# A change to a kernel

A Trainium2 kernel in raw Bass. Each change is traced through the code before it is run; then its result is given, and at the end why.

## The inputs

From the reference program:

~~~python
kernel_name = 'mk_early_fusion_embed_d1_tok_img256_r4_ad0d34'
~~~

The reference program's inputs, by name, type and shape:

~~~text
x: float32 [8, 64, 128, 128]
x_txt: int32 [8, 77]
itok_BS_0_4999: int32 [8, 77]
fside_BS_outcomes: float32 [8, 77]
fside_BS_delta_ts: float32 [8, 77]
L0_tok_W_q: float32 [64, 64]
L0_tok_W_k: float32 [64, 64]
L0_tok_W_v: float32 [64, 64]
L0_tok_W_o1: float32 [64, 16]
L0_tok_b_o1: float32 [16]
L0_tok_ln_g: float32 [16]
L0_tok_ln_b: float32 [16]
L0_tok_W_o2: float32 [16, 16]
L0_tok_b_o2: float32 [16]
L0_txt_h_qa: float32 [5000, 64]
L0_txt_h_v: float32 [2000, 64]
L0_txt_h_r: float32 [1250, 64]
L0_txt_E_type_w: float32 [3, 16]
L0_txt_W_o: float32 [1]
L0_txt_W_delta: float32 [1]
L0_txt_W_proj_w: float32 [64, 82]
L0_txt_W_proj_b: float32 [64]
L0_txt_ln_gamma: float32 [64]
L0_txt_ln_beta: float32 [64]
L0_attn_Wk: float32 [64, 64]
L0_attn_Wq: float32 [64, 64]
L0_attn_Wv: float32 [64, 64]
L0_attn_Wlr: float32 [64, 1]
L0_attn_blr: float32 [1]
L0_attn_Ws: float32 [2, 64, 64]
L0_attn_bs: float32 [2, 64]
L0_ffn_router_w1: float32 [64, 32]
L0_ffn_router_b1: float32 [32]
L0_ffn_router_w2: float32 [32, 6]
L0_ffn_router_b2: float32 [6]
L0_ffn_expert_w1: float32 [6, 64, 64]
L0_ffn_expert_b1: float32 [6, 64]
L0_ffn_expert_w2: float32 [6, 64, 64]
L0_ffn_expert_b2: float32 [6, 64]
L0_ffn_expert_w3: float32 [6, 64, 64]
L0_ffn_expert_b3: float32 [6, 64]
~~~

## The kernel

This version passes the check below. Parts that the changes do not touch are left out, as marked.

~~~python
from contextlib import ExitStack
import concourse.bass as bass
import numpy as np
from concourse import mybir
F32 = mybir.dt.float32
BF16 = mybir.dt.bfloat16
I32 = mybir.dt.int32
U32 = mybir.dt.uint32
ALU = mybir.AluOpType
ACT = mybir.ActivationFunctionType
AX = mybir.AxisListType.X
P = 128
IMAGES, C, H, W = 8, 64, 128, 128
# ... lines 14 to 19 left out
SLOTS = IMAGES + 1
GROUP = 3
COLS = CHUNKS * C
PAIRS = CHUNKS // 2
# ... lines 24 to 28 left out
EXPERTS = 6
RH = 32
EPAIRS = EXPERTS // 2
LR, WD, MAX_ALR = 0.001, 0.01, 0.1
LN_EPS = 1e-5
RING = 4
ROUT = 2 * EXPERTS
PRIME = 8
GELU_C, GELU_A = 0.7978845608028654, 0.044715
ROUND = 8388608.0
# ... lines 39 to 45 stand in the diff
        ("txtw", C), ("txtg", C), ("txtb", C), ("txts", 2),
        ("outc", TXT_CHUNKS), ("dt", TXT_CHUNKS)]
def columns(entries):
    at, where = 0, {}
    for name, n in entries:
        where[name] = (at, n)
        at += n
    return where, at
def build(nc, x_pairs, x_ref, early, late, txt_idx, txt_table, type_table, out):
    with ExitStack() as ctx:
        def sb(name, shape, dt=F32):
            return ctx.enter_context(nc.sbuf_tensor(name, shape, dt))
# ... lines 58 to 60 left out
        def sem(name):
            if name not in sems:
                sems[name] = ctx.enter_context(nc.semaphore(name))
            return sems[name]
        w_early = sb("w_early", [P, columns(EARLY)[1]])
        w_late = sb("w_late", [P, columns(LATE)[1]])
        def par(name, rows=P):
            tile, entries = (w_early, EARLY) if name in dict(EARLY) else (w_late, LATE)
            at, n = columns(entries)[0][name]
            return tile[0:rows, at:at + n]
# ... lines 71 to 103 left out
        ho = sb("ho", [P, C])
        h_all = sb("h_all", [P, SLOTS + 1, COLS])
        q_all = sb("q_all", [P, SLOTS, COLS])
# ... lines 107 to 112 stand in the diff
        grad2 = sb("grad2", [P, 258])
        gpar = sb("gpar", [P, 2 * C + 2])
        gtmp = sb("gtmp", [P, 2 * C + 2])
        npar = sb("npar", [P, 2 * C + 2])
        junk = sb("junk", [P, COLS])
        nw = sb("nw", [P, 2, 128])
        hnb = sb("hnb", [P, 2])
        hb = sb("hb", [P, 3])
# ... lines 121 to 142 left out
        b_kv = ctx.enter_context(nc.psum_tensor("b_kv", [P, 2 * COLS], F32))
        b_k = b_kv[:, 0:COLS]
        b_v = [b_kv[:, COLS:2 * COLS], bank("b_v1")]
        b_w = bank("b_w")
        b_aux = [bank("b_aux0"), bank("b_aux1"), bank("b_aux2")]
# ... lines 148 to 153 left out
        gathered_last = [sem(f"gathered_last{j}") for j in range(PAIRS)]
# ... lines 155 to 161 left out
        s_dve, s_act = sem("s_dve"), sem("s_act")
        def made(name):
            return sem("made_" + name)
        def read(name):
            return sem("read_" + name)
        AUX = ["grad", "qf", "off1", "qry", "u", "og", "k0", "off2", "z1", "v", "z2", "lr", "q", "hq", "k1t", "dk", "dz2t", "dz1t"]
        AUX_Q = [n for n in AUX if n in ("qf", "qry", "off1", "og", "off2")]
        AUX_B = ["grad", "u", "z1", "k0", "z2", "v", "lr", "q", "hq", "k1t", "dk", "dz2t", "dz1t"]
        bank_of = {n: b_aux[k % 3] for k, n in enumerate(AUX)}
# ... lines 171 to 237 left out
        CAUX = [x for t in sorted(PE_ROUNDS) for part in PE_ROUNDS[t] for x in part]
# ... lines 239 to 244 left out
            return same[-1] if same else None
        l1_made, e1_done, l2_made, l3_made = sem("l1_made"), sem("e1_done"), [sem("l2a_made"), sem("l2b_made")], sem("l3_made")
        l3_half = sem("l3_half")
# ... lines 248 to 253 stand in the diff
                                                                              "rout_done"))
        cmade = lambda n: sem(f"made_c_{n}")
        cread = lambda n: sem(f"read_c_{n}")
        TH = [T[n] for n in ("sg1", "sg2", "lr", "s1", "s2", "d2")]
        ZB = [T[n] for n in ("k1", "dp", "dz2", "res", "dz1", "sq")]
        SI = [T[n] for n in ("u", "k0", "uT", "d1", "k1t", "dz2t")]
# ... lines 260 to 266 left out
        def phase3_sync(sp):
# ... lines 268 to 270 left out
            for t in range(UNITS):
# ... lines 272 to 276 left out
                for b in range(2):
                    rows = slice(b * EXPERTS + 2 * p, b * EXPERTS + 2 * p + 2)
                    sp.dma_start(shares[b * C:(b + 1) * C, t % SHARES, :, :],
                                 rout_out[s, rows, :].unsqueeze(0).broadcast_to([C, 2, COLS])
                                 ).then_inc(shares_in[t % SHARES], 16)
                if p == EPAIRS - 1 and s > 0:
# ... lines 283 to 297 stand in the diff
                if op is not None:
                    pe.wait_ge(u2_done if op[0] == "rb" else cread(op[0]), op[1] + 1)
            def c1(name, s):
                n = s + 1
                at = CAUX.index((name, s))
                wait_read(last_in(place[(name, s)], CAUX[:at]))
                dst = cbank[(name, s)]
                if name == "z1":
# ... lines 306 to 311 stand in the diff
                    last = pe.matmul(dst[:, :], par("centre"), h_of(s), start=True, stop=True)
                elif name == "va":
                    pe.wait_ge(square_done, n)
                    for j in range(PAIRS):
# ... lines 316 to 361 left out
            def eb3(s):
                after(pe, y_done, s - 1)
                pe.wait_ge(cread("r3"), s + 1)
                pe.matmul(y_bank[s % 2][:, :], par("eb3", ROUT), routT[:, s % GROUP, :], start=True, stop=False,
                          skip_group_check=True).then_inc(sem("eb3_made"), 1)
# ... lines 367 to 386 left out
            for t in range(ROUNDS):
# ... lines 388 to 398 left out
                if t >= 4:
                    l3(t - 4, 1)
# ... lines 401 to 407 stand in the diff
                    z, layer = ("z1", 0) if name == "g1" else ("z2", 1)
                    act.wait_ge(cmade(z), n)
                    if layer == 0:
                        after(act, u2_done, n - SETS)
                    act.activation(TH[s % SETS][:, :], cbank[(z, s)][:, :], ACT.Tanh, bias=hnb[:, layer:layer + 1], scale=0.5)
                    act.activation(ZB[s % SETS][:, :], cbank[(z, s)][:, :], ACT.Identity, bias=hnb[:, layer:layer + 1],
                                   scale=0.5).then_inc(cread(z), 1)
# ... lines 415 to 417 left out
                if name == "uc":
                    copy(q_of(s), cbank[("ce", s)][:, :]).then_inc(cread("ce"), 1)
# ... lines 420 to 424 left out
                if name == "rt":
# ... lines 426 to 428 left out
                    copy(routT[:, s % GROUP, :], cbank[("r3", s)][0:ROUT, :]).then_inc(cread("r3"), 1)
# ... lines 430 to 443 left out
            for t in range(ROUNDS):
                c1_part(t, 0)
                for x in (1, 0):
                    if 1 <= t <= UNITS:
# ... lines 448 to 450 left out
                        act.activation(e2[:, u % 3, x, :], e2_bank[x][:, :], ACT.Relu,
                                       bias=par("eb2")[:, e:e + 1]).then_inc(e2_done[x], 1)
                    if x == 1 and t < UNITS:
                        act.wait_ge(l1_made, t + 1)
                        for y in range(2):
                            after(act, l2_made[y], t - 1)
# ... lines 457 to 490 stand in the diff
                th, zb, si = TH[s % SETS], ZB[s % SETS], SI[s % SETS]
                if name in ("s1", "s2"):
                    dve.wait_ge(cread("z1" if name == "s1" else "z2"), n)
                    if name == "s2":
# ... lines 495 to 643 left out
        def _(pe):
            ident = par("ident")
            def transpose4(dst, src, width=128):
                for j in range(PAIRS):
                    last = pe.transpose(dst[:, j * 128:(j + 1) * 128], src[:, j * width:j * width + 128], ident)
                return last
# ... lines 650 to 656 left out
                def mm(dst, lhsT, rhs, **kw):
                    return pe.matmul(dst, lhsT, rhs, start=True, stop=True, **kw)
# ... lines 659 to 682 left out
            def mlp_stage(name, order, now, before):
                def mm(w, src):
                    return pe.matmul(dst[:, :], w, src[:, :], start=True, stop=True)
# ... lines 686 to 688 left out
                    pe.wait_ge(sem("normed"), now("n"))
# ... lines 690 to 707 left out
                elif name == "hq":
                    tokens, turn = (T["sq"], par("unscale")) if order is AUX else (h_all[:, SLOTS, :], ident)
                    pe.matmul(dst[:, :], par("mq"), T["uT"][:, :], start=True, stop=False, skip_group_check=True)
                    for j in range(PAIRS):
                        cols = slice(j * 128, (j + 1) * 128)
                        last = pe.matmul(dst[:, cols], tokens[:, cols], turn, start=False, stop=(j == PAIRS - 1),
                                         skip_group_check=True)
                elif name == "k1t":
                    for j in range(PAIRS):
                        cols = slice(j * 128, (j + 1) * 128)
# ... lines 718 to 720 left out
                elif name == "dk":
                    pe.wait_ge(sem("dz2_done"), now("dz2"))
# ... lines 723 to 725 left out
                elif name == "dz1t":
                    pe.wait_ge(sem("dz1_done"), now("dz1"))
                    last = transpose4(dst, T["dz1"])
                last.then_inc(made(name), 1)
            def gradients(n, order, now, before):
                bank_free("grad", order, now, before)
                dst = bank_of["grad"]
                pe.wait_ge(read("dz2t"), n)
                for j in range(PAIRS):
                    cols = slice(j * 128, (j + 1) * 128)
                    pe.matmul(dst[:, 0:128], T["k1t"][:, cols], T["dz2t"][:, cols], start=(j == 0),
                              stop=(j == PAIRS - 1))
                pe.wait_ge(read("dz1t"), n)
                for j in range(PAIRS):
                    cols = slice(j * 128, (j + 1) * 128)
                    last = pe.matmul(dst[:, 128:256], T["u"][:, cols], T["dz1t"][:, cols], start=(j == 0),
                                     stop=(j == PAIRS - 1))
                last.then_inc(made("grad"), 1)
            lng_at = columns(EARLY)[0]["lng"][0]
            def keep_busy(n):
                for _ in range(n):
                    pe.matmul(b_smp[:, 0:256], ident, w_early[:, lng_at:lng_at + 256], start=True, stop=True)
            pe.wait_ge(params_in, 16)
            first = lambda name: PRIME + 1
            keep_busy(4)
            for name in AUX_Q:
# ... lines 752 to 754 left out
                points_stage(name, AUX_Q, first, None)
            pe.wait_ge(late_in, 16)
            points_stage("qry", AUX_Q, first, None)
            pe.wait_ge(sem("txt_cat_done"), 1)
            pe.wait_ge(txt_gathered, 32 * TXT_CHUNKS)
            pe.wait_ge(read("og"), PRIME + 1)
            pe.wait_ge(read("off2"), PRIME + 1)
# ... lines 762 to 768 stand in the diff
            last.then_inc(made("txt_t"), 1)
            pe.wait_ge(read("txt_t"), 1)
            for j in range(TXT_CHUNKS):
                last = pe.matmul(b_aux[0][:, j * C:(j + 1) * C], T["s1" if j == 4 else "k1"][0:CAT, (j % 4) * 128:(j % 4) * 128 + 128],
                                 par("txtw", CAT), start=True, stop=True)
            last.then_inc(made("txt_p"), 1)
            pe.wait_ge(read("txt_p"), 1)
            pe.wait_ge(read("mkw1"), 1)
            with pe.Fori(0, IMAGES) as i:
# ... lines 778 to 784 left out
                def sum_corners(c):
                    pe.wait_ge(smp_copied, i * CHUNKS + (PRIME + c))
                    for j in range(PAIRS):
                        pe.wait_ge(weighed, i * (PAIRS * CHUNKS) + (2 * PRIME + PAIRS * c + j + 1))
                        for k in range(4):
                            last = pe.matmul(b_smp[:, j * 128:(j + 1) * 128],
                                             gathw[:, c % 2, k, j * 128:(j + 1) * 128], ident,
                                             is_transpose=True, start=(k == 0), stop=(k == 3))
                    last.then_inc(summed, 1)
                def keys_values(c):
# ... lines 795 to 797 left out
                    for j in range(PAIRS):
                        cols = slice(j * 128, (j + 1) * 128)
# ... lines 800 to 806 left out
                for r in range(CHUNKS):
# ... lines 808 to 810 left out
                    if r == 0:
                        gradients(i + PRIME, AUX, now, before)
                    for name in EARLIER.get(r, []):
                        (points_stage if name in AUX_Q else mlp_stage)(name, AUX, now, before)
                    keys_values(r)
                    for name in LATER.get(r, []):
                        (points_stage if name in AUX_Q else mlp_stage)(name, AUX, now, before)
            last_now = lambda name: PRIME + IMAGES + 1
# ... lines 819 to 828 stand in the diff
            chain = [0]
            def link(ins):
                chain[0] += 1
                ins.then_inc(s_act, 1)
                act.wait_ge(s_act, chain[0])
            def copy(dst, src):
                return act.activation(dst, src, ACT.Identity)
# ... lines 836 to 838 left out
            def moved(dst, name, now):
                act.wait_ge(made(name), now(name))
                copy(dst, bank_of[name][:, 0:dst.shape[1]]).then_inc(read(name), 1)
            def squares(slot_ap, now):
                act.wait_ge(sem("mean_done"), now("m"))
                act.sem_inc(sem("squares_started"), 1)
                for c in range(CHUNKS):
                    ins = act.activation(junk[:, c * C:(c + 1) * C], slot_ap[:, c * C:(c + 1) * C], ACT.Square,
                                         bias=stat[:, 1, c:c + 1], accum_out=var[:, 0, c:c + 1])
                ins.then_inc(sem("var_done"), 1)
            def means(slot_ap, n):
                act.wait_ge(attended, n)
                act.sem_inc(sem("means_started"), 1)
                for c in range(CHUNKS):
                    ins = act.activation(T["sq"][:, c * C:(c + 1) * C], slot_ap[:, c * C:(c + 1) * C], ACT.Copy,
                                         scale=-1.0 / C, accum_out=stat[:, 1, c:c + 1])
                ins.then_inc(sem("mean_done"), 1)
            def normalise(dst, src, n):
                act.wait_ge(sem("rstd_done"), n)
                act.sem_inc(sem("normalise_started"), 1)
                for c in range(CHUNKS):
                    ins = act.activation(dst[:, c * C:(c + 1) * C], src[:, c * C:(c + 1) * C], ACT.Identity,
                                         bias=stat[:, 3, c:c + 1], scale=rstd[:, 0, c:c + 1])
                ins.then_inc(sem("normed"), 1)
            def mlp_part(part, now, slot_ap, q_ap, hq_ap):
                if part == "means":
                    means(slot_ap, now("attended"))
                if part == "squares":
                    squares(slot_ap, now)
                if part == "normalise":
                    act.wait_ge(made("grad"), now("grad"))
                    normalise(T["u"], slot_ap, now("rstd"))
                if part == "sg1":
                    act.wait_ge(made("z1"), now("z1"))
                    sigmoid(T["sg1"][:, :], bank_of["z1"][:, :], hb[:, 0:1]).then_inc(sem("sg1_done"), 1)
                if part == "sg2":
                    act.wait_ge(made("z2"), now("z2"))
                    sigmoid(T["sg2"][:, :], bank_of["z2"][:, :], hb[:, 1:2]).then_inc(sem("sg2_done"), 1)
                if part == "lr":
                    act.wait_ge(made("lr"), now("lr"))
                    act.activation(T["lr"][:, :], bank_of["lr"][:, :], ACT.Tanh, bias=hb[:, 2:3], scale=0.5
                                   ).then_inc(read("lr"), 1)
                if part == "q":
                    act.wait_ge(made("q"), now("q"))
                    copy(q_ap, bank_of["q"][:, :]).then_inc(read("q"), 1)
                if part == "hq":
                    act.wait_ge(made("hq"), now("hq"))
                    copy(hq_ap, bank_of["hq"][:, :]).then_inc(read("hq"), 1)
                if part == "u":
                    moved(T["uT"][:, :], "u", now)
                if part == "bias_sums":
                    act.activation(T["d1"][:, :], T["dz1"][:, :], ACT.Copy, accum_out=bias_sums[:, 0:1])
                    act.activation(T["d2"][:, :], T["dz2"][:, :], ACT.Copy, accum_out=bias_sums[:, 1:2]
                                   ).then_inc(sem("bias_summed"), 1)
                if part in ("k0", "k1t", "dz2t", "dz1t"):
                    moved(T[part][:, :], part, now)
            def points_part(part, now):
# ... lines 896 to 899 left out
                if part == "square":
                    act.wait_ge(sem("hidden_done"), now("a"))
                    act.activation(ot[:, :], oh[:, :], ACT.Square, scale=GELU_A ** 0.5).then_inc(sem("gelu_square"), 1)
                if part == "gelu":
                    act.wait_ge(sem("gelu_arg"), now("a"))
                    act.activation(otanh[:, :], ot[:, :], ACT.Tanh, scale=GELU_C).then_inc(sem("gelu_tanh"), 1)
                if part == "og":
                    moved(ogT[:, :], "og", now)
            first = lambda name: PRIME + 1
            act.wait_ge(sem("ones_set"), 1)
            act.activation(otanh[:, 0:1], ones[:, :], ACT.Tanh)
            act.wait_ge(params_in, 16)
            for part in ("qf", "square", "gelu", "og", "qry"):
                points_part(part, first)
# ... lines 914 to 920 stand in the diff
            act.wait_ge(late_in, 16)
            link(act.activation(hb[:, 0:2], par("par")[:, 2 * C:2 * C + 2], ACT.Copy, scale=0.5))
            link(act.activation(hb[:, 2:3], par("blr"), ACT.Copy, scale=0.5))
            with act.Fori(0, IMAGES) as i:
# ... lines 925 to 940 left out
                for r in range(CHUNKS):
# ... lines 942 to 944 left out
                    copy(smpT[:, r % 2, :], b_smp[:, :]).then_inc(smp_copied, 1)
# ... lines 946 to 949 left out
                    if r == 0:
                        act.wait_ge(read("qry"), i + (PRIME + 1))
                        copy(qry[:, :], qry_next[:, :]).then_inc(qry_moved, 1)
                    parts(LATER.get(r, []))
                    if r == 7:
                        act.activation(par("lossw"), par("lossw"), ACT.Copy, bias=MAX_ALR / C, scale=0.0
                                       ).then_inc(sem("lossw_set"), 1)
            act.sem_clear(s_act)
# ... lines 958 to 969 stand in the diff
            steps = [0]
            def step(ins):
                steps[0] += 1
                ins.then_inc(s_dve, 1)
                return steps[0]
            def sync():
                dve.wait_ge(s_dve, steps[0])
            def link(ins):
                step(ins)
                sync()
            def bc(ap, n):
                return ap.unsqueeze(len(ap.shape)).broadcast_to(list(ap.shape) + [n])
            def chunked(ap):
                return ap.rearrange("p (n c) -> p n c", n=CHUNKS)
            def rsqrt_of(*tiles, first=True, newtons=3):
# ... lines 985 to 1004 left out
            def points_round(r, now, tokens):
                if r == 2:
                    hv = oh[:, :].rearrange("p (n k) -> p n k", n=CHUNKS)
                    tv = ot[:, :].rearrange("p (n k) -> p n k", n=CHUNKS)
                    dve.wait_ge(made("off1"), now("off1"))
                    dve.tensor_tensor(oh[:, :], bank_of["off1"][:, 0:128], par("bo1"), ALU.add).then_inc(read("off1"), 1)
# ... lines 1011 to 1029 left out
                if r == 4:
                    pv = px[:, :, :].rearrange("p n a -> p (n a)")
                    cv = corner[:, :, :].rearrange("p n a -> p (n a)")
                    dve.wait_ge(made("off2"), now("off2"))
# ... lines 1034 to 1053 left out
            def rows_live(half, now):
                cols = slice(half * 32, half * 32 + 32)
                dve.tensor_scalar(row[:, cols], row_next[:, cols], row_base[:, 0:1], None, ALU.add
                                  ).then_inc((rows_a, rows_b)[half], 1)
            def add_bias_sums(n):
                dve.wait_ge(sem("bias_summed"), n)
                step(dve.tensor_tensor(grad[:, 256:258], grad[:, 256:258], bias_sums[:, :], ALU.add))
            def add_grads(n):
                dve.wait_ge(made("grad"), n)
                dve.wait_ge(read("grad"), n - 1)
                dve.tensor_tensor(grad[:, 0:256], grad[:, 0:256], bank_of["grad"][:, 0:256], ALU.add
                                  ).then_inc(read("grad"), 1)
            def mlp_round(r, now, slot_ap):
                if r == 5:
                    dve.wait_ge(sem("sg1_done"), now("z1"))
                    dve.scalar_tensor_tensor(T["s1"][:, :], bank_of["z1"][:, :], par("par")[:, 2 * C:2 * C + 1],
                                             T["sg1"][:, :], ALU.add, ALU.mult).then_inc(read("z1"), 1)
                    dve.wait_ge(read("z1"), now("z1"))
                    link(dve.scalar_tensor_tensor(T["d1"][:, :], T["s1"][:, :], 1.0, T["sg1"][:, :],
# ... lines 1073 to 1079 stand in the diff
                    dve.scalar_tensor_tensor(T["s2"][:, :], bank_of["z2"][:, :], par("par")[:, 2 * C + 1:2 * C + 2],
                                             T["sg2"][:, :], ALU.add, ALU.mult).then_inc(read("z2"), 1)
                    dve.wait_ge(read("z2"), now("z2"))
                    dve.wait_ge(read("v"), now("v"))
                    step(dve.scalar_tensor_tensor(T["d2"][:, :], T["s2"][:, :], 1.0, T["sg2"][:, :],
                                                  ALU.subtract, ALU.mult))
                    step(dve.tensor_tensor(T["res"][:, :], T["res"][:, :], T["s2"][:, :], ALU.add))
                    dve.wait_ge(read("lr"), now("lr"))
                    step(dve.scalar_tensor_tensor(T["dp"][:, :], T["lr"][:, :], 1.0, par("lossw"), ALU.add, ALU.mult))
                    sync()
                    step(dve.tensor_tensor(T["d2"][:, :], T["s2"][:, :], T["d2"][:, :], ALU.subtract))
                    step(dve.tensor_tensor(T["dp"][:, :], T["dp"][:, :], T["res"][:, :], ALU.mult))
                    sync()
                    dve.tensor_tensor(T["dz2"][:, :], T["dp"][:, :], T["d2"][:, :], ALU.mult).then_inc(sem("dz2_done"), 1)
                if r == 7:
                    dve.wait_ge(made("dk"), now("dk"))
                    dve.tensor_tensor(T["dp"][:, :], T["dp"][:, :], bank_of["dk"][:, :], ALU.add
                                      ).then_inc(read("dk"), 1)
                    dve.wait_ge(read("dk"), now("dk"))
                    dve.tensor_tensor(T["dz1"][:, :], T["dp"][:, :], T["d1"][:, :], ALU.mult).then_inc(sem("dz1_done"), 1)
# ... lines 1100 to 1134 left out
            first = lambda name: PRIME + 1
# ... lines 1136 to 1152 left out
            dve.sem_inc(sem("weights_ready"), 1)
# ... lines 1154 to 1162 left out
            for tile in (T["dz2"], T["dz1"], T["u"], b_k, b_v[0], b_v[1]):
# ... lines 1164 to 1169 left out
            points_round("shares", first, None)
            dve.wait_ge(rows_b, PRIME + 1)
            link(dve.tensor_scalar(row_base[:, :], row_base[:, :], float(H * W), None, ALU.add))
            step(dve.tensor_copy(wts[:, :, :].rearrange("p n k -> p (n k)"),
                                 wts_next[:, :, :, :].rearrange("p n a b -> p (n a b)")))
            for tile in (qry, h_all[:, 1, :]):
# ... lines 1176 to 1182 stand in the diff
            dve.memset(txt_cat[:, :, CAT - 1:CAT], 1.0).then_inc(sem("txt_cat_done"), 1)
            nt = TXT_CHUNKS
            tx = T["res"][:, 0:nt * C].rearrange("p (n c) -> p n c", n=nt)
            ty = T["sq"][:, 0:nt * C].rearrange("p (n c) -> p n c", n=nt)
            proj = b_aux[0][:, 0:nt * C].rearrange("p (n c) -> p n c", n=nt)
            dve.wait_ge(made("txt_p"), 1)
            link(dve.tensor_reduce(stat[:, 0, 0:nt], proj, AX, ALU.add))
            link(dve.tensor_scalar(stat[:, 1, 0:nt], stat[:, 0, 0:nt], -1.0 / C, None, ALU.mult))
            dve.tensor_tensor(tx, proj, bc(stat[:, 1, 0:nt], C), ALU.add).then_inc(read("txt_p"), 1)
# ... lines 1192 to 1200 left out
            with dve.Fori(0, IMAGES) as i:
# ... lines 1202 to 1222 left out
                for r in range(CHUNKS):
# ... lines 1224 to 1232 left out
                    if r == 0:
                        dve.wait_ge(ref_in, i * 16 + 32)
                        dve.wait_ge(made("qf"), i + (PRIME + 1))
# ... lines 1236 to 1244 left out
                    if r == 7:
# ... lines 1246 to 1251 left out
                        mlp_round(r, now, slot(i))
                sync()
            dve.sem_clear(s_dve)
            steps[0] = 0
# ... lines 1256 to 1277 stand in the diff
    for m in ms:
        out[r:r + m.shape[0], c:c + m.shape[1]] = m
        r, c = r + m.shape[0], c + m.shape[1]
    return out
def kernel(**inputs):
# ... lines 1283 to 1287 left out
    mem = {k[8:]: v for k, v in a.items() if k.startswith("L0_attn_")}
    ffn = {k[7:]: v for k, v in a.items() if k.startswith("L0_ffn_")}
    def rows(v, n=P):
        return np.broadcast_to(v.reshape(1, -1), (n, v.size))
    def pack(entries, parts):
        where, total = columns(entries)
        out = np.zeros((P, total), np.float32)
        for name, m in parts.items():
            at, n = where[name]
# ... lines 1297 to 1312 left out
    eye = np.eye(P, dtype=np.float32)
    early = pack(EARLY, {
        "ident": eye, "wo1": blocks([tok["W_o1"]] * 2), "wo2": blocks([tok["W_o2"]] * CHUNKS),
        "bo1": rows(np.tile(tok["b_o1"], CHUNKS)), "lng": rows(np.tile(tok["ln_g"], CHUNKS)),
        "lnb": rows(np.tile(tok["ln_b"], CHUNKS)), "bo2": rows(np.tile(tok["b_o2"], CHUNKS)),
# ... lines 1318 to 1324 left out
    lossw = np.broadcast_to(live, (2, C, COLS)).reshape(P, COLS) * np.float32(MAX_ALR / C)
    half = np.kron(np.eye(2), np.ones((C, C)))
# ... lines 1327 to 1332 left out
    w1, w2, w3 = ffn["expert_w1"], ffn["expert_w2"], ffn["expert_w3"]
    col = lambda v: v.reshape(-1, 1)
    late = pack(LATE, {
        "wq2": blocks([tok["W_q"].T] * 2), "wk2": blocks([tok["W_k"].T] * 2), "wv2": blocks([tok["W_v"].T] * 2),
        "mk": blocks([mem["Wk"]] * 2), "mv": blocks([mem["Wv"]] * 2), "mq": blocks([mem["Wq"]] * 2),
        "mlr": blocks([np.broadcast_to(mem["Wlr"], (C, C))] * 2),
# ... lines 1339 to 1346 stand in the diff
        "ew1": np.tile(np.concatenate([w1[e] for e in experts], axis=1), (2, 1)),
        "eb1": ffn["expert_b1"].reshape(EPAIRS, P).T,
        "ew2": np.concatenate([w2[2 * p:2 * p + 2].reshape(P, C) for p in pairs], axis=1),
# ... lines 1350 to 1373 left out
    return np.concatenate([image, text], axis=1)
~~~

## The check

Each version is built for the chip and then run in the instruction-level simulator with its race detector on. The run must end, and the outputs must be finite and agree with the reference within bounds. A version can fail by a data race, a semaphore race, a deadlock, NaN or inf, wrong values, a read of memory that it has not written, or a refusal by the build. The simulator fills memory that was never written with NaN and refuses most reads of bytes that still belong to an earlier tile.

## Change 1, to the kernel above

~~~diff
--- before.py
+++ after.py
@@ -39,7 +39,7 @@
 RSQRT_SEED = 1597463007.0
 EARLY = [("ident", 128), ("wo1", 2 * HID), ("wo2", 128), ("bo1", 128), ("lng", 128), ("lnb", 128), ("bo2", 128), ("refw", 32), ("refpx", 16)]
 LATE = [("wq2", 128), ("wk2", 128), ("wv2", 128), ("mk", 128), ("mv", 128), ("mlr", 128), ("mq", 128), ("mw1", 128), ("mw2", 128), ("mw2t", 128),
-        ("mkrep", 128), ("par", 2 * C + 2), ("blr", 1), ("stack", 128), ("gmask", 256), ("lossw", 512),
+        ("mkrep", 128), ("par", 2 * C + 2), ("blr", 1), ("stacks", 256), ("lossw", 512),
         ("rw1", 2 * RH), ("rb1", 1), ("rw2", 4 * EXPERTS), ("rb2", CHUNKS * EXPERTS), ("first", CHUNKS * EXPERTS),
         ("ew1", EPAIRS * 128), ("eb1", EPAIRS), ("ew2", EPAIRS * C), ("eb2", EXPERTS), ("ew3", EPAIRS * 128),
         ("eb3", 128), ("unscale", 128), ("centre", 128), ("average", 2),
@@ -107,6 +107,7 @@
         T = {n: sb("t_" + n, [P, COLS]) for n in
              "u uT k0 sg1 s1 k1 d1 sg2 s2 d2 res lr dp dz2 dz1 k1t dz2t dz1t sq".split()}
         mvk = sb("mvk", [P, 128])
+        mkw2 = sb("mkw2", [P, 128])
         ones = sb("ones", [P, 1])
         grad = sb("grad", [P, 258])
         bias_sums = sb("bias_sums", [P, 2])
@@ -248,6 +249,8 @@
         e2_done, e2r_done = ([sem(f"{n}{x}") for x in "ab"] for n in ("e2_done_", "e2r_done_"))
         rout_stored, shares_in = [sem(f"rout_stored{k}") for k in range(GROUP)], [sem(f"shares_in{k}") for k in range(SHARES)]
         y_done, stored, updated = sem("y_done"), sem("stored"), sem("updated")
+        updated_deep, updated_bias = sem("updated_deep"), sem("updated_bias")
+        LAST_SLOT = PRIME + IMAGES + 1
         k1_done, h2_done, square_done, u2_done = sem("k1_done"), sem("h2_done"), sem("square_done"), sem("u2_done")
         rstd_done = sem("c_rstd_done")
         shifted, exp_done, gap_done, gape_done, rout_done = (sem(n) for n in ("shifted", "exp_done", "gap_done", "gape_done",
@@ -283,15 +286,138 @@
                     store(s - 1)
             store(SLOTS - 1)
             sp.wait_ge(stored, 16 * SLOTS)
+        def last_slot_tensor(pe, keep_busy, transpose4, gradients):
+            ident = par("ident")
+            z2, v, lr, k0 = b_k, b_v[0], b_v[1], b_w
+            def mm(dst, w, src, start=True, stop=True):
+                return pe.matmul(dst[:, :], w, src[:, :], start=start, stop=stop, skip_group_check=True)
+            keep_busy(19)
+            pe.wait_ge(sem("normed"), LAST_SLOT)
+            pe.wait_ge(read("dz2t"), LAST_SLOT - 1)
+            transpose4(b_aux[1], T["u"]).then_inc(made("u"), 1)
+            keep_busy(2)
+            pe.wait_ge(read("u"), LAST_SLOT)
+            pe.wait_ge(read("dz1t"), LAST_SLOT - 1)
+            mm(b_aux[2], par("mw1"), T["uT"]).then_inc(made("z1"), 1)
+            mm(z2, mkw2[:, :], T["uT"], stop=False)
+            pe.wait_ge(sem("s1_ready"), 1)
+            mm(z2, par("mw2"), T["s1"], start=False).then_inc(made("z2"), 1)
+            mm(lr, par("mlr"), T["uT"]).then_inc(made("lr"), 1)
+            mm(v, mvk[:, :], T["uT"], stop=False)
+            mm(v, ident, T["s1"], start=False, stop=False)
+            pe.wait_ge(sem("s2_ready"), 1)
+            mm(v, ident, T["s2"], start=False).then_inc(made("v"), 1)
+            mm(k0, par("mk"), T["uT"]).then_inc(made("k0"), 1)
+            keep_busy(1)
+            pe.wait_ge(sem("dz2_done"), LAST_SLOT)
+            mm(z2, par("mw2t"), T["dz2"]).then_inc(made("dk"), 1)
+            transpose4(b_aux[2], T["dz2"]).then_inc(made("dz2t"), 1)
+            pe.wait_ge(read("k0"), LAST_SLOT)
+            for j in range(PAIRS):
+                cols = slice(j * 128, (j + 1) * 128)
+                for part, first in (("k0", True), ("s1", False)):
+                    last = pe.matmul(b_aux[1][:, cols], T[part][:, cols], ident, is_transpose=True, start=first, stop=not first)
+            last.then_inc(made("k1t"), 1)
+            pe.wait_ge(sem("dz1_done"), LAST_SLOT)
+            pe.wait_ge(read("lr"), LAST_SLOT)
+            transpose4(b_v[1], T["dz1"]).then_inc(made("dz1t"), 1)
+            pe.wait_ge(read("v"), LAST_SLOT)
+            mm(v, par("mq"), T["uT"]).then_inc(made("q"), 1)
+            gradients(LAST_SLOT, AUX_B, lambda name: PRIME + SLOTS + 1, lambda name: LAST_SLOT)
+        def last_slot_scalar(act, copy):
+            def moved(name, src):
+                act.wait_ge(made(name), LAST_SLOT)
+                copy(T[name][:, :], src[:, :]).then_inc(read(name), 1)
+            act.wait_ge(made("u"), LAST_SLOT)
+            copy(T["uT"][:, :], b_aux[1][:, :]).then_inc(read("u"), 1)
+            act.wait_ge(made("z1"), LAST_SLOT)
+            act.activation(T["sq"][:, :], b_aux[2][:, :], ACT.Tanh, bias=hb[:, 0:1], scale=0.5).then_inc(sem("th1_done"), 1)
+            act.wait_ge(sem("th1_done"), 1)
+            act.activation(T["sg1"][:, :], T["sq"][:, :], ACT.Copy, bias=0.5, scale=0.5).then_inc(sem("sg1_done"), 1)
+            act.wait_ge(made("z2"), LAST_SLOT)
+            act.activation(T["dz1t"][:, :], b_k[:, :], ACT.Tanh, bias=hb[:, 1:2], scale=0.5).then_inc(sem("th2_done"), 1)
+            act.wait_ge(sem("th2_done"), 1)
+            act.activation(T["sg2"][:, :], T["dz1t"][:, :], ACT.Copy, bias=0.5, scale=0.5).then_inc(sem("sg2_done"), 1)
+            act.wait_ge(made("lr"), LAST_SLOT)
+            act.activation(T["lr"][:, :], b_v[1][:, :], ACT.Tanh, bias=hb[:, 2:3], scale=0.5).then_inc(read("lr"), 1)
+            moved("k0", b_w)
+            moved("dz2t", b_aux[2])
+            moved("k1t", b_aux[1])
+            act.wait_ge(made("q"), LAST_SLOT)
+            copy(q_all[:, IMAGES, :], b_v[0][:, :]).then_inc(read("q"), 1)
+            act.wait_ge(made("hq"), LAST_SLOT)
+            copy(h_all[:, IMAGES, :], b_w[:, :]).then_inc(read("hq"), 1)
+        def last_slot_vector(dve, step, sync, link):
+            full = MAX_ALR / C
+            step(dve.memset(nw[:, :, :], 0.0))
+            step(dve.tensor_scalar(npar[:, :], par("par"), 1.0 - LR * WD, None, ALU.mult))
+            dve.wait_ge(made("z1"), LAST_SLOT)
+            step(dve.tensor_scalar(T["k1"][:, :], b_aux[2][:, :], 0.5, hb[:, 0:1], ALU.mult, ALU.add))
+            dve.wait_ge(sem("th1_done"), 1)
+            sync()
+            dve.scalar_tensor_tensor(T["s1"][:, :], T["sq"][:, :], 1.0, T["k1"][:, :], ALU.add, ALU.mult
+                                     ).then_inc(sem("s1_ready"), 1)
+            dve.wait_ge(sem("sg1_done"), LAST_SLOT)
+            dve.wait_ge(sem("s1_ready"), 1)
+            link(dve.scalar_tensor_tensor(T["d1"][:, :], T["s1"][:, :], 1.0, T["sg1"][:, :], ALU.subtract, ALU.mult))
+            step(dve.tensor_tensor(T["d1"][:, :], T["s1"][:, :], T["d1"][:, :], ALU.subtract))
+            dve.wait_ge(made("z2"), LAST_SLOT)
+            step(dve.tensor_scalar(T["res"][:, :], b_k[:, :], 0.5, hb[:, 1:2], ALU.mult, ALU.add))
+            dve.wait_ge(sem("th2_done"), 1)
+            sync()
+            dve.scalar_tensor_tensor(T["s2"][:, :], T["dz1t"][:, :], 1.0, T["res"][:, :], ALU.add, ALU.mult
+                                     ).then_inc(sem("s2_ready"), 1)
+            dve.wait_ge(sem("sg2_done"), LAST_SLOT)
+            dve.wait_ge(sem("s2_ready"), 1)
+            link(dve.scalar_tensor_tensor(T["d2"][:, :], T["s2"][:, :], 1.0, T["sg2"][:, :], ALU.subtract, ALU.mult))
+            step(dve.tensor_tensor(T["d2"][:, :], T["s2"][:, :], T["d2"][:, :], ALU.subtract))
+            dve.wait_ge(read("lr"), LAST_SLOT)
+            dve.wait_ge(made("v"), LAST_SLOT)
+            dve.scalar_tensor_tensor(T["dp"][:, :], T["lr"][:, :], 1.0, b_v[0][:, :], ALU.add, ALU.mult
+                                     ).then_inc(read("v"), 1)
+            dve.wait_ge(read("v"), LAST_SLOT)
+            sync()
+            dve.scalar_tensor_tensor(T["dz2"][:, :], T["dp"][:, :], full, T["d2"][:, :], ALU.mult, ALU.mult
+                                     ).then_inc(sem("dz2_done"), 1)
+            dve.wait_ge(sem("dz2_done"), LAST_SLOT)
+            step(dve.tensor_reduce(bias_sums[:, 1:2], T["dz2"][:, :], AX, ALU.add))
+            dve.wait_ge(made("dk"), LAST_SLOT)
+            link(dve.scalar_tensor_tensor(T["dp"][:, :], T["dp"][:, :], full, b_k[:, :], ALU.mult, ALU.add))
+            dve.tensor_tensor(T["dz1"][:, :], T["dp"][:, :], T["d1"][:, :], ALU.mult).then_inc(sem("dz1_done"), 1)
+            dve.wait_ge(sem("dz1_done"), LAST_SLOT)
+            step(dve.tensor_reduce(bias_sums[:, 0:1], T["dz1"][:, :], AX, ALU.add))
+            dve.wait_ge(made("dz1t"), LAST_SLOT)
+            dve.tensor_copy(T["dz1t"][:, :], b_v[1][:, :]).then_inc(read("dz1t"), 1)
+            sync()
+            step(dve.tensor_tensor(grad[:, 256:258], grad[:, 256:258], bias_sums[:, :], ALU.add))
+            dve.wait_ge(made("grad"), PRIME + SLOTS + 1)
+            dve.wait_ge(read("grad"), PRIME + SLOTS)
+            sync()
+            dve.tensor_tensor(grad[:, 0:256], grad[:, 0:256], b_aux[0][:, 0:256], ALU.add).then_inc(sem("grad_whole"), 1)
         def phase23_tensor(pe, keep_busy):
             ident = par("ident")
-            pe.wait_ge(sem("grad_masked"), 1)
-            pe.matmul(b_aux[0][:, 0:258], par("stack"), grad[:, :], start=True, stop=True).then_inc(made("gsum"), 1)
-            keep_busy(2)
+            pe.wait_ge(sem("grad_whole"), 1)
+            for b in range(2):
+                layers = grad[:, 0:256].rearrange("p (l b j) -> p l b j", l=2, b=2)[:, :, b, :]
+                pe.matmul(b_aux[1][:, 0:128].rearrange("p (l j) -> p l j", l=2), par("stacks")[:, b * 128:(b + 1) * 128],
+                          layers, start=(b == 0), stop=(b == 1))
+            for b in range(2):
+                last = pe.matmul(b_aux[1][:, 128:130], par("stacks")[:, b * 128:(b + 1) * 128], grad[:, 256:258],
+                                 start=(b == 0), stop=(b == 1), skip_group_check=True)
+            last.then_inc(made("gsum"), 1)
+            keep_busy(1)
             pe.wait_ge(sem("ghat_done"), 1)
-            pe.matmul(b_aux[1][:, 0:C], par("mkrep", C), gtmp[0:C, 0:C], start=True, stop=True
+            pe.matmul(b_aux[2][:, 0:C], par("mkrep", C), gtmp[0:C, 0:C], start=True, stop=True
                       ).then_inc(made("gw1"), 1)
-            keep_busy(8)
+            pe.wait_ge(read("k0"), LAST_SLOT)
+            pe.matmul(b_w[:, :], par("mq"), T["uT"][:, :], start=True, stop=False, skip_group_check=True)
+            for j in range(PAIRS):
+                cols = slice(j * 128, (j + 1) * 128)
+                last = pe.matmul(b_w[:, cols], h_all[:, SLOTS, cols], ident, start=False, stop=(j == PAIRS - 1),
+                                 skip_group_check=True)
+            last.then_inc(made("hq"), 1)
+            pe.wait_ge(read("q"), LAST_SLOT)
+            pe.wait_ge(read("hq"), LAST_SLOT)
             pe.wait_ge(updated, 1)
             half = [slice(0, C), slice(C, P)]
             def wait_read(op):
@@ -306,6 +432,7 @@
                     last = pe.matmul(dst[:, :], nw[:, 0, :], q_of(s), start=True, stop=True)
                 elif name == "z2":
                     pe.wait_ge(k1_done, n)
+                    pe.wait_ge(updated_deep, 1)
                     last = pe.matmul(dst[:, :], nw[:, 1, :], q_of(s), start=True, stop=True)
                 elif name == "ce":
                     pe.wait_ge(h2_done, n)
@@ -401,7 +528,7 @@
                 c1_part(t, 1)
                 c1_part(t, 2)
         def phase3_scalar(act, copy):
-            act.wait_ge(updated, 1)
+            act.wait_ge(updated_bias, 1)
             def c1(name, s):
                 n = s + 1
                 if name in ("g1", "g2"):
@@ -457,34 +584,33 @@
                         act.activation(e1[:, t % 2, :], e1_bank[:, :], ACT.Relu,
                                        bias=par("eb1")[:, t % EPAIRS:t % EPAIRS + 1]).then_inc(e1_done, 1)
                     c1_part(t, 2 - x)
-        def phase23_vector(dve, steps, step, sync, link, bc, chunked, rsqrt_of, add_bias_sums, add_grads):
-            step(dve.memset(nw[:, :, :], 0.0))
-            step(dve.tensor_scalar(npar[:, :], par("par"), 1.0 - LR * WD, None, ALU.mult))
-            add_bias_sums(PRIME + SLOTS)
-            add_grads(PRIME + SLOTS + 1)
-            dve.wait_ge(read("grad"), PRIME + SLOTS + 1)
-            step(dve.tensor_tensor(grad[:, 0:256], grad[:, 0:256], par("gmask"), ALU.mult))
+        def phase23_vector(dve, step, sync, link, bc, rsqrt_of):
+            w1, w2, bs = slice(0, C), slice(C, 2 * C), slice(2 * C, 2 * C + 2)
+            def ratio(at, g):
+                link(dve.tensor_copy(grad2[:, at], g))
+                link(dve.scalar_tensor_tensor(gpar[:, at], grad2[:, at], -1.0, grad2[:, at], ALU.mult, ALU.max))
+                link(dve.tensor_scalar(gpar[:, at], gpar[:, at], 1e-8, None, ALU.add))
+                link(dve.reciprocal(gpar[:, at], gpar[:, at]))
+            def move(at):
+                link(dve.tensor_tensor(gpar[:, at], gpar[:, at], grad2[:, at], ALU.mult))
+                link(dve.scalar_tensor_tensor(npar[:, at], gpar[:, at], -LR, npar[:, at], ALU.mult, ALU.add))
+            def place_blocks(k, at, done):
+                step(dve.tensor_copy(nw[0:C, k, 0:C], npar[0:C, at]))
+                sync()
+                dve.tensor_copy(nw[C:P, k, C:P], npar[C:P, at]).then_inc(done, 1)
+            dve.wait_ge(made("gsum"), 1)
+            dve.tensor_copy(gtmp[0:C, 0:C], b_aux[1][0:C, C:2 * C]).then_inc(sem("ghat_done"), 1)
+            ratio(bs, b_aux[1][:, bs])
+            dve.wait_ge(made("gw1"), 1)
+            ratio(w1, b_aux[2][:, 0:C])
+            move(w1)
+            place_blocks(0, w1, updated)
+            move(bs)
+            dve.tensor_scalar(hnb[:, :], npar[:, bs], 0.5, None, ALU.mult).then_inc(updated_bias, 1)
+            ratio(w2, b_aux[1][:, 0:C])
+            move(w2)
+            place_blocks(1, w2, updated_deep)
             sync()
-            dve.sem_inc(sem("grad_masked"), 1)
-            dve.wait_ge(made("gsum"), 1)
-            link(dve.tensor_copy(grad2[:, :], b_aux[0][:, 0:258]))
-            dve.tensor_tensor(gtmp[:, 0:C], grad2[:, 128:128 + C], grad2[:, 128 + C:256], ALU.add
-                              ).then_inc(sem("ghat_done"), 1)
-            step(dve.tensor_tensor(gpar[:, C:2 * C], grad2[:, 0:C], grad2[:, C:2 * C], ALU.add))
-            step(dve.tensor_copy(gpar[:, 2 * C:], grad2[:, 256:258]))
-            dve.wait_ge(made("gw1"), 1)
-            link(dve.tensor_copy(gpar[:, 0:C], b_aux[1][:, 0:C]))
-            link(dve.scalar_tensor_tensor(gtmp[:, :], gpar[:, :], -1.0, gpar[:, :], ALU.mult, ALU.max))
-            link(dve.tensor_scalar(gtmp[:, :], gtmp[:, :], 1e-8, None, ALU.add))
-            link(dve.reciprocal(gtmp[:, :], gtmp[:, :]))
-            link(dve.tensor_tensor(gtmp[:, :], gtmp[:, :], gpar[:, :], ALU.mult))
-            link(dve.scalar_tensor_tensor(npar[:, :], gtmp[:, :], -LR, npar[:, :], ALU.mult, ALU.add))
-            for k in range(2):
-                for b in range(2):
-                    half = slice(b * C, (b + 1) * C)
-                    step(dve.tensor_copy(nw[half, k, half], npar[half, k * C:(k + 1) * C]))
-            sync()
-            dve.tensor_scalar(hnb[:, :], npar[:, 2 * C:], 0.5, None, ALU.mult).then_inc(updated, 1)
             def c1(name, s):
                 n = s + 1
                 k = s - BATCH[BATCH_OF[s]][0]
@@ -762,7 +888,8 @@
             pe.wait_ge(read("qry"), PRIME + 1)
             pe.transpose(b_aux[2][:, 0:128], par("mk"), ident).then_inc(made("mkt"), 1)
             pe.wait_ge(read("mkt"), 1)
-            pe.matmul(b_aux[2][:, 128:256], T["sg1"][:, 0:128], par("mw1"), start=True, stop=True
+            pe.matmul(b_aux[2][:, 128:256], T["sg1"][:, 0:128], par("mw1"), start=True, stop=True)
+            pe.matmul(b_aux[2][:, 256:384], T["sg1"][:, 0:128], par("mw2"), start=True, stop=True
                       ).then_inc(made("mkw1"), 1)
             for j in range(TXT_CHUNKS):
                 last = pe.transpose(b_aux[j // 4][0:CAT, (j % 4) * 128:(j % 4) * 128 + 128], txt_cat[:, j, :], ident)
@@ -819,10 +946,7 @@
             last_before = lambda name: PRIME + IMAGES
             gradients(PRIME + IMAGES, AUX, last_now, last_before)
             pe.wait_ge(smp_copied, PRIME + IMAGES * CHUNKS)
-            for name in AUX_B[1:]:
-                keep_busy({"u": 19, "z1": 2, "z2": 3, "dk": 4, "dz1t": 2}.get(name, 0))
-                mlp_stage(name, AUX_B, last_now, lambda name: PRIME + IMAGES)
-            gradients(PRIME + IMAGES + 1, AUX_B, lambda name: PRIME + SLOTS + 1, last_now)
+            last_slot_tensor(pe, keep_busy, transpose4, gradients)
             phase23_tensor(pe, keep_busy)
         @block.scalar
         def _(act):
@@ -914,7 +1038,8 @@
             act.wait_ge(made("mkt"), 1)
             copy(T["sg1"][:, 0:128], b_aux[2][:, 0:128]).then_inc(read("mkt"), 1)
             act.wait_ge(made("mkw1"), 1)
-            copy(par("mw1"), b_aux[2][:, 128:256]).then_inc(read("mkw1"), 1)
+            copy(par("mw1"), b_aux[2][:, 128:256])
+            copy(mkw2[:, :], b_aux[2][:, 256:384]).then_inc(read("mkw1"), 1)
             act.wait_ge(made("txt_t"), 1)
             copy(T["k1"][0:CAT, 0:512], b_aux[0][0:CAT, :])
             copy(T["s1"][0:CAT, 0:128], b_aux[1][0:CAT, 0:128]).then_inc(read("txt_t"), 1)
@@ -958,12 +1083,10 @@
             chain[0] = 0
             act.wait_ge(scored, IMAGES * CHUNKS + PRIME)
             act.activation(prob[:, 1, :, :], score[:, 1, :, :], ACT.Exp, scale=DH ** -0.5).then_inc(exped, 1)
-            last_now = lambda name: PRIME + IMAGES + 1
             mlp_part("bias_sums", None, None, None, None)
             act.wait_ge(sem("mean_done"), PRIME + IMAGES + 1)
             act.activation(T["sq"][:, :], T["u"][:, :], ACT.Square).then_inc(sem("var_done"), 1)
-            for part in ("u", "sg1", "k0", "sg2", "lr", "q", "hq", "k1t", "dz2t", "dz1t", "bias_sums"):
-                mlp_part(part, last_now, h_all[:, SLOTS, :], q_all[:, IMAGES, :], h_all[:, IMAGES, :])
+            last_slot_scalar(act, copy)
             phase3_scalar(act, copy)
         @block.vector
         def _(dve):
@@ -1073,7 +1196,7 @@
                                                   ALU.subtract, ALU.mult))
                     step(dve.tensor_tensor(T["d1"][:, :], T["s1"][:, :], T["d1"][:, :], ALU.subtract))
                     dve.wait_ge(made("v"), now("v"))
-                    dve.tensor_tensor(T["res"][:, :], T["s1"][:, :], bank_of["v"][:, :], ALU.subtract
+                    dve.tensor_tensor(T["res"][:, :], T["s1"][:, :], bank_of["v"][:, :], ALU.add
                                       ).then_inc(read("v"), 1)
                 if r == 6:
                     dve.wait_ge(sem("sg2_done"), now("z2"))
@@ -1176,7 +1299,7 @@
                 step(dve.memset(tile[:, :], 0.0))
             step(dve.memset(prob[:, :, :, :], 1.0))
             dve.wait_ge(late_in, 16)
-            step(dve.tensor_tensor(mvk[:, :], par("mv"), par("mk"), ALU.subtract))
+            step(dve.tensor_tensor(mvk[:, :], par("mk"), par("mv"), ALU.subtract))
             step(dve.tensor_scalar(txt_cat[:, :, C + TYPE_DIM], par("outc"), par("txts")[:, 0:1], None, ALU.mult))
             step(dve.tensor_scalar(txt_cat[:, :, C + TYPE_DIM + 1], par("dt"), par("txts")[:, 1:2], None, ALU.mult))
             sync()
@@ -1256,22 +1379,20 @@
             for r in range(CHUNKS, CHUNKS + 2):
                 scores_and_attention(r, (IMAGES - 1) * CHUNKS + PRIME, h_all[:, SLOTS, :])
             dve.wait_ge(attended, IMAGES * CHUNKS + PRIME)
-            last_now = lambda name: PRIME + IMAGES + 1
-            add_bias_sums(PRIME + IMAGES)
             link(dve.tensor_reduce(stat[:, 0, :], chunked(h_all[:, SLOTS, :]), AX, ALU.add))
             link(dve.tensor_scalar(stat[:, 1, :], stat[:, 0, :], -1.0 / C, None, ALU.mult))
-            add_grads(PRIME + IMAGES + 1)
             dve.tensor_tensor(chunked(T["u"][:, :]), chunked(h_all[:, SLOTS, :]), bc(stat[:, 1, :], C), ALU.add
                               ).then_inc(sem("mean_done"), 1)
+            add_bias_sums(PRIME + IMAGES)
+            add_grads(PRIME + IMAGES + 1)
             dve.wait_ge(sem("var_done"), PRIME + IMAGES + 1)
             link(dve.tensor_reduce(var[:, 0, :], chunked(T["sq"][:, :]), AX, ALU.add))
             link(dve.tensor_scalar(var[:, 0, :], var[:, 0, :], 1.0 / C, LN_EPS, ALU.mult, ALU.add))
             rsqrt()
             dve.tensor_tensor(chunked(T["u"][:, :]), chunked(T["u"][:, :]), bc(rstd[:, 0, :], C), ALU.mult
                               ).then_inc(sem("normed"), 1)
-            for r in range(5, 8):
-                mlp_round(r, last_now, h_all[:, SLOTS, :])
-            phase23_vector(dve, steps, step, sync, link, bc, chunked, rsqrt_of, add_bias_sums, add_grads)
+            last_slot_vector(dve, step, sync, link)
+            phase23_vector(dve, step, sync, link, bc, rsqrt_of)
 def blocks(ms):
     out = np.zeros((sum(m.shape[0] for m in ms), sum(m.shape[1] for m in ms)), np.float32)
     r = c = 0
@@ -1339,8 +1460,8 @@
         "mw1": blocks([mem["Ws"][0]] * 2), "mw2": blocks([mem["Ws"][1]] * 2), "mw2t": blocks([mem["Ws"][1].T] * 2),
         "mkrep": np.tile(mem["Wk"], (1, 2)),
         "par": np.tile(np.concatenate([mem["Ws"][0], mem["Ws"][1], col(mem["bs"][0]), col(mem["bs"][1])], axis=1), (2, 1)),
-        "blr": rows(mem["blr"]), "stack": np.tile(np.eye(C, dtype=np.float32), (2, 2)),
-        "gmask": np.tile(half.astype(np.float32), (1, 2)), "lossw": lossw,
+        "blr": rows(mem["blr"]), "stacks": np.kron(np.eye(2), np.tile(np.eye(C), (1, 2))).astype(np.float32),
+        "lossw": lossw,
         "rw1": blocks([ffn["router_w1"]] * 2), "rb1": col(np.tile(ffn["router_b1"], 4)),
         "rw2": blocks([ffn["router_w2"]] * 4), "rb2": rows(np.tile(ffn["router_b2"], CHUNKS)),
         "first": rows(np.tile(np.arange(EXPERTS, 0, -1).astype(np.float32), CHUNKS)),
~~~

### Trace

1. Hunks in order.
   - LATE: `stack` and `gmask` become `stacks` (256 columns).
   - New SBUF tensor `mkw2` [128,128]. New semaphores `updated_deep` and `updated_bias`. `LAST_SLOT` = 8+8+1 = 17.
   - New `last_slot_tensor`, `last_slot_scalar` and `last_slot_vector` use b_aux[0..2], b_k, b_v[0], b_v[1] and b_w.
   - `phase23_tensor` sums gradients into b_aux[1], and `gw1` goes to b_aux[2]. The hq matmul moves there, into b_w.
   - Phase 3: z2 waits `updated_deep`, and ACT waits `updated_bias`.
   - `phase23_vector` is rewritten in three column ranges.
   - Set-up: a second product goes into b_aux[2] columns 256:384 and is copied to `mkw2`.
   - Callers: the PE loop over `AUX_B[1:]`, the ACT parts and `mlp_round(5..7)` go. `mvk` and the sign of `res` flip. Some DVE lines are reordered.

2. Set-up. `mkw2` is written by ACT before `read("mkw1")`, and PE has `pe.wait_ge(read("mkw1"), 1)` before its image loop. ACT's first copy, into `par("mw1")`, carries no increment. The increment is on the second ACTIVATE of the same strict-FIFO engine. The source `par("mw2")` is covered by the earlier `late_in` wait. This closes.

3. Sign flip. `mvk` was mv−mk and is now mk−mv. `res` was s1−v and is now s1+v, so the in-loop value is unchanged. The last slot accumulates u·mvk + s1 + s2 in `v`, which is the same sum as `res + s2`. `T["dp"]` then takes (lr+1)·v, and `full` = MAX_ALR/C is applied in both uses: dz2 = dp·full·d2, and dp·full + dk. The values agree.

4. PSUM groups. b_k and b_v[0] are 512 fp32 columns each of a 1024-column tensor, so they are separate 2 KiB banks. z2 opens with start=True, waits for `s1_ready`, and closes in b_k with no other group there. v does the same in b_v[0]. For gsum, columns 0:128 finish both accumulations before 128:130 starts, so clearing the bank's bits loses nothing. The operands are legal: DVE has one PSUM tensor input in each instruction.

5. Could s1 wait in a circle? PE makes z1 (17) and ACT gives `th1_done`. DVE makes `k1`, then s1 and `s1_ready`. PE closes z2, ACT gives `th2_done`, and DVE makes s2. PE closes v and `read("lr")` comes from ACT, so dz2 is reached. This part flows.

6. Do ACT and DVE meet in a bank? After `made("z1")`, ACT's Tanh and DVE's `tensor_scalar` both read b_aux[2] unordered. The same happens with b_k after `made("z2")`. The Trainium skill's PSUM page says a ScalarE read beside a VectorE read of one bank and quadrant does collide on silicon. Whether the race detector reports two reads is not shown, so this stays open as a lesser risk.

7. What waits went with the removed `mlp_round(7)`? It held `bank_of["dk"][:, :], ALU.add` with `.then_inc(read("dk"), 1)`. The replacement is `link(dve.scalar_tensor_tensor(T["dp"][:, :], T["dp"][:, :], full, b_k[:, :], ...))`. `link` increments only `s_dve`, so `read("dk")` is not incremented in the last slot. The old count reached 17 there, and now it stops at 16. `read("z1")` and `read("z2")` stop at 16 as well.

8. Who still needs 17? PE ends with `gradients(LAST_SLOT, AUX_B, lambda name: PRIME + SLOTS + 1, lambda name: LAST_SLOT)`, whose first line is `bank_free("grad", order, now, before)`.
   - Banks follow `b_aux[k % 3]` over AUX: grad 0, k0 6, v 9, q 12 and dk 15 share b_aux[0].
   - In AUX_B, grad is first, so its predecessor by wrap is dk, whose turn comes from `before`, which is 17.
   - The body of `bank_free` is left out. Its meaning is visible from the waits the change writes out by hand: u (4) in b_aux[1] waits `read("dz2t")` at 16, and z1 (8) in b_aux[2] waits `read("dz1t")` at 16. These are exactly the wrapped last users of those banks at the old `before`.
   - The same rule for grad gives `read("dk") >= 17`. The old final call also used 17, and the old DVE code supplied it.

9. Consequence of step 8. PE stops at 16 < 17 before the last gradient matmuls. DVE finishes `dz1t` and stops at `dve.wait_ge(made("grad"), PRIME + SLOTS + 1)`, which is 18. ACT copies q and stops at `made("hq")`, which PE issues later. SP waits for phase 3. No printed line raises `read("dk")` again, since phase 3 uses `c_` names.

10. Are the operands of those matmuls ordered, should PE pass? `gradients` waits `read("dz2t")` and then reads `T["k1t"]`. The old ACT order was `"k1t", "dz2t"`, so dz2t implied k1t. The new order is `moved("dz2t", b_aux[2])` and then `moved("k1t", b_aux[1])`.
   - ACT's increment for dz2t therefore precedes the k1t copy. PE's other waits include `read("lr")`, `read("v")`, `dz1_done` and `read("k0")`, and none follows that copy.
   - `read("k1t")` has no printed wait at 17. The write of `T["k1t"]` and PE's read are unordered.
   - The gsum write to b_aux[1] is likewise unordered with ACT's read there. The later `read("q")` wait comes too late. This is a second, independent fault, a data race.

11. Remaining places.
   - b_aux[2] is rewritten by dz2t after `dz2_done`, which covers both z1 readers.
   - b_k is rewritten for dk after the same wait, and `sg2_done` covers Tanh.
   - b_v[1] takes dz1t after `read("lr")`, and b_v[0] takes q after `read("v")`.
   - `T["dz1t"]` as tanh scratch is read by ACT before `sg2_done` and by DVE before its own later write.
   - `updated` follows the two block copies through `sync()`, and `nw[:, 1]` is guarded by `updated_deep`.

12. Weighing. Steps 8 and 9 meet first: PE is expected to stand in `bank_free("grad", ...)` on a count that the removed DVE line no longer supplies, on every schedule. The hidden body is the only reserve. If it asked for less, the unordered `T["k1t"]` of step 10 would be the failure. The forecast is a hang, with the data race second.

Verdict before the run: it deadlocks (chance of passing: 6 in 100).

### Result

The version failed with a data race.

~~~text
RaceCondition: Single-core race (core 0)
WRITE(t_u) without proper synchronization with prior op READ(t_u) which is PE instruction #2127, but this WRITE is only synchronized with PE instructions through #2122.
Prior Instruction I-1087 :  PE Matmult wait:S[read_dz1t]>=16 out=[dt.float32@b_aux0_set+128:[[512, 128], [1, 128]]] in=[dt.float32@t_dz1t_set:[[512, 128], [1, 128]], dt.float32@t_u_set:[[512, 128], [1, 128]]] start_tensor_calc=True stop_tensor_calc=False tile_size=(128, 128) tile_position=(0, 0) 
Current Instruction I-3342 : DVE TensorTensor wait:S[s_dve]>=12 out=[dt.float32@t_u_set:[[512, 128], [1, 512]]] in=[dt.float32@h_all_set+4608:[[5120, 128], [1, 512]], dt.float32@stat_set+8:[[64, 128], [1, 8], [0, 64]]] op=AluOpType.add  update:S[mean_done]++1
~~~

## Trying a fix

DVE I-3342, the mean subtraction that writes `T["u"]`, is unordered with PE #2127 (I-1087). That PE matmul, in `gradients(PRIME + IMAGES, ...)`, reads `T["u"]` into b_aux[0] columns 128:256; DVE is ordered only through #2122. The change moved `add_grads(PRIME + IMAGES + 1)` below the subtraction and with it the wait for `made("grad")` at 17, which that group's last matmul raises. The repair restores that wait before the write and leaves the addition in its new place. The same slip, an order lost with a moved or removed line, stands twice more: `T["k1t"]` has no wait now that its copy follows dz2t's, and `read("dk")` stops at 16 while `bank_free` likely wants 17.

~~~diff
--- before.py
+++ after.py
@@ -324,4 +324,5 @@
             pe.wait_ge(read("v"), LAST_SLOT)
             mm(v, par("mq"), T["uT"]).then_inc(made("q"), 1)
+            pe.wait_ge(read("k1t"), LAST_SLOT)
             gradients(LAST_SLOT, AUX_B, lambda name: PRIME + SLOTS + 1, lambda name: LAST_SLOT)
         def last_slot_scalar(act, copy):
@@ -383,5 +384,7 @@
             step(dve.tensor_reduce(bias_sums[:, 1:2], T["dz2"][:, :], AX, ALU.add))
             dve.wait_ge(made("dk"), LAST_SLOT)
-            link(dve.scalar_tensor_tensor(T["dp"][:, :], T["dp"][:, :], full, b_k[:, :], ALU.mult, ALU.add))
+            dve.scalar_tensor_tensor(T["dp"][:, :], T["dp"][:, :], full, b_k[:, :], ALU.mult, ALU.add
+                                     ).then_inc(read("dk"), 1)
+            dve.wait_ge(read("dk"), LAST_SLOT)
             dve.tensor_tensor(T["dz1"][:, :], T["dp"][:, :], T["d1"][:, :], ALU.mult).then_inc(sem("dz1_done"), 1)
             dve.wait_ge(sem("dz1_done"), LAST_SLOT)
@@ -1382,4 +1385,5 @@
             link(dve.tensor_reduce(stat[:, 0, :], chunked(h_all[:, SLOTS, :]), AX, ALU.add))
             link(dve.tensor_scalar(stat[:, 1, :], stat[:, 0, :], -1.0 / C, None, ALU.mult))
+            dve.wait_ge(made("grad"), PRIME + IMAGES + 1)
             dve.tensor_tensor(chunked(T["u"][:, :]), chunked(h_all[:, SLOTS, :]), bc(stat[:, 1, :], C), ALU.add
                               ).then_inc(sem("mean_done"), 1)
~~~

The wait at 17 puts every read by `gradients(PRIME + IMAGES, ...)` before the DVE write, and PE reaches that increment before it needs `normed`. `read("dk")` now reaches 17, and its wait replaces the link before dz1. ACT raises `read("k1t")` to 17 before it waits for q, so no circle appears. The remaining risk is a left-out wait or a later unordered access that the early stop hid; that risk is moderate. Chance of passing: 80 in 100.

The patched version failed with a data race.

~~~text
PsumBankConflict: PSUM bank conflict (core 0): Activation READ(b_aux2) and the earlier DVE READ(b_aux2) both use PSUM bank 7, partitions 0-31, and nothing orders them: the earlier instruction is DVE instruction #1394 and engine Activation is only synchronized with DVE instructions through #1391. Two engines may not access one 2048-byte PSUM bank within the same 32-partition quadrant at the same time, reads included and whether or not their bytes overlap (here partitions 0-127 on DVE and 0-127 on Activation): the bank is one single-ported RAM per partition and the hardware does not arbitrate. On trn2 the NEFF runs to completion and NRT reports TRAINIUM_NC_ERROR_TYPE_PSUM_COLLISION (NRT_EXEC_COMPLETED_WITH_ERR, code 1004), a colliding read can return corrupted data and a colliding Activation or DVE write is mostly dropped; measured for every pairing of a PE write, an Activation read or write and a DVE read or write in one block, clean across quadrants and across banks. Order the two with a semaphore wait, or put them on different banks. (neuron-cc's scheduler fences such pairs, in a pa
~~~

### A second try, on top of the first

The run no longer reports `T["u"]`; that fault is gone and one it hid shows, the pair trace step 6 left open. The Activation read is ACT's Tanh on z1 in b_aux[2], bank 7; the earlier DVE #1394 is `step(...)` into `T["k1"]` from that bank. Both start on `made("z1")`, and ACT is ordered only through DVE #1391. The message is cut at its end, after the remedy. The change set it off: formerly DVE waited for `sg1_done` before its read. DVE's waits for `th1_done`, and likewise `th2_done` for b_k, must precede its reads, where they add no semaphore. A third place: `updated` releases PE before `ratio(w2, ...)` reads b_aux[1], likely a phase 3 bank; that ratio moves ahead of the `gw1` wait.

~~~diff
--- before.py
+++ after.py
@@ -354,6 +354,6 @@
             step(dve.tensor_scalar(npar[:, :], par("par"), 1.0 - LR * WD, None, ALU.mult))
             dve.wait_ge(made("z1"), LAST_SLOT)
+            dve.wait_ge(sem("th1_done"), 1)
             step(dve.tensor_scalar(T["k1"][:, :], b_aux[2][:, :], 0.5, hb[:, 0:1], ALU.mult, ALU.add))
-            dve.wait_ge(sem("th1_done"), 1)
             sync()
             dve.scalar_tensor_tensor(T["s1"][:, :], T["sq"][:, :], 1.0, T["k1"][:, :], ALU.add, ALU.mult
@@ -364,6 +364,6 @@
             step(dve.tensor_tensor(T["d1"][:, :], T["s1"][:, :], T["d1"][:, :], ALU.subtract))
             dve.wait_ge(made("z2"), LAST_SLOT)
+            dve.wait_ge(sem("th2_done"), 1)
             step(dve.tensor_scalar(T["res"][:, :], b_k[:, :], 0.5, hb[:, 1:2], ALU.mult, ALU.add))
-            dve.wait_ge(sem("th2_done"), 1)
             sync()
             dve.scalar_tensor_tensor(T["s2"][:, :], T["dz1t"][:, :], 1.0, T["res"][:, :], ALU.add, ALU.mult
@@ -605,4 +605,5 @@
             dve.tensor_copy(gtmp[0:C, 0:C], b_aux[1][0:C, C:2 * C]).then_inc(sem("ghat_done"), 1)
             ratio(bs, b_aux[1][:, bs])
+            ratio(w2, b_aux[1][:, 0:C])
             dve.wait_ge(made("gw1"), 1)
             ratio(w1, b_aux[2][:, 0:C])
@@ -611,5 +612,4 @@
             move(bs)
             dve.tensor_scalar(hnb[:, :], npar[:, bs], 0.5, None, ALU.mult).then_inc(updated_bias, 1)
-            ratio(w2, b_aux[1][:, 0:C])
             move(w2)
             place_blocks(1, w2, updated_deep)
~~~

Each DVE read now follows the Tanh of its bank, and each Tanh waits for a PE result that needs of DVE only what DVE does before that read (`normed`, then `s1_ready`), so no circle is formed. The `sync()` after each read still covers it. The moved ratio uses its own columns of `grad2` and `gpar`, so its values stay and `updated` follows every gradient bank read. The remaining risk is moderate: an access in left-out phase 3 code that the early stop has hidden. Chance of passing: 80 in 100.

The patched version passed the check.

The runs confirm that the race on `T["u"]` and the bank conflict on b_aux[2] are gone; the patched version was not run on a chip. Both are cured by waits. The hunks for `read("dk")`, `read("k1t")`, b_k and `ratio(w2, ...)` were not tested alone, and the first and last of these rest on guesses at left-out lines. Given up: the mean subtraction ahead of `made("grad")` at 17, each DVE bank read beside its Tanh, and `updated` before w2's ratio.

## Why change 1 failed

The rule for `T["u"]`: engines run in parallel unless a semaphore orders them, as the Trainium skill's architecture page says. `dve.wait_ge(made("grad"), n)`, the first line of `add_grads`, protected the write before the change. A chip could overwrite `u` under the matmul and spoil the gradient; whether timing would meet is not run.

The second rule: two engines need an order on one PSUM bank and quadrant, even for two reads.

The trace in hindsight. Step 11, "Remaining places", is where the check failed. Step 1 had recorded "Some DVE lines are reordered", but no step opened that hunk. Listing the waits inside `add_grads` would have shown one leaving the path to the write of `T["u"]`, with `T["u"][:, cols]` printed as an operand in `gradients`.

Step 12's ranking was therefore wrong: the reported write comes before the last slot's own work. Step 6 saw the two readers of b_aux[2] but left them as a lesser risk; the second run reported that pair as a failure. The hang expected in steps 7 to 9 and the race of step 10 were not seen in a run, since both places were patched before the simulator reached them.

Step 11 also checked `updated` without noting that `ratio(w2, b_aux[1][:, 0:C])` reads PSUM after it, when PE may already have entered phase 3. Which banks phase 3 writes is left out, so whether that is a fault is not shown; the patched version reads that bank earlier.

To carry over. When a change moves a helper call later on one engine, list the waits inside the helper and check each access it used to precede, here the overwrite of a buffer that the PE was still reading.
